# A change to a kernel

A Trainium2 kernel in raw Bass. Each change is traced through the code before it is run; then its result is given, and at the end why.

## The inputs

From the reference program:

~~~python
kernel_name = 'mk_lm_tower_d1_tok_ids512_r4_a87ce0'
~~~

The reference program's inputs, by name, type and shape:

~~~text
x: int32 [16, 128]
L0_tok_emb_2: float32 [25000, 128]
L0_tok_emb_3: float32 [25000, 128]
L0_tok_emb_4: float32 [25000, 128]
L0_tok_proj_w: float32 [128, 384]
L0_tok_proj_b: float32 [128]
L0_attn_Wq: float32 [128, 128]
L0_attn_bq: float32 [128]
L0_attn_Wk: float32 [128, 128]
L0_attn_bk: float32 [128]
L0_attn_Wv: float32 [128, 128]
L0_attn_bv: float32 [128]
L0_attn_Wo: float32 [128, 128]
L0_attn_bo: float32 [128]
L0_ffn_gate_weight: float32 [1, 128, 8]
L0_ffn_experts: float32 [8, 128, 128]
~~~

## The kernel

This version passes the check below. Parts that the changes do not touch are left out, as marked.

~~~python
from contextlib import ExitStack
import concourse.bass as bass
from concourse import mybir
F32 = mybir.dt.float32
BF16 = mybir.dt.bfloat16
F16 = mybir.dt.float16
I32 = mybir.dt.int32
U32 = mybir.dt.uint32
ALU = mybir.AluOpType
ACT = mybir.ActivationFunctionType
AX = mybir.AxisListType
P = 128
T, S, D = 16, 128, 128
H = 8
HD = D // H
NG = 3
VOCAB = 25000
E = 8
CAP = S // E
SUPER = 4
TPS = 4
SPT = P // T
SPS = SPT * TPS
SINKHORN_ITERS = 8
LN_EPS = 1e-5
GATE_EPS = 1e-6
ROUND = float(3 * 2 ** 22)
# ... lines 28 to 41 stand in the diff
C_SIN = C_COS + T
C_ALL_OF_ROW = C_SIN + T
# ... lines 44 to 47 left out
class Chain:
    def __init__(self, eng, sem, per=0):
        self.eng, self.sem, self.per, self.n = eng, sem, per, 0
    def begin(self):
        self.n = 0
    def step(self, ins, k=0):
        self.n += 1
        ins.then_inc(self.sem, 1)
        self.eng.wait_ge(self.sem, k * self.per + self.n)
def wait_freed(eng, sem, count):
    if not (isinstance(count, int) and count == 0):
        eng.wait_ge(sem, count)
def lm_layer(nc, x_win, emb_2, emb_3, emb_4, weights, experts, bias_rows, consts, rope, pick, edge, out):
    with ExitStack() as ctx:
        def sb(name, shape, dt=F32):
            return ctx.enter_context(nc.sbuf_tensor(name, shape, dt))
        def sem(name):
            return ctx.enter_context(nc.semaphore(name))
        def halves(name, shape):
            return [sb(name + "_hi", shape, F16), sb(name + "_lo", shape, F16)]
        w_sb = sb("w_sb", [P, W_ALL])
        c_sb = sb("c_sb", [P, C_ALL])
        rope_h = sb("rope_h", [P, 2, T, 32], F16)
        pick_sb = sb("pick_sb", [P, 2, T * SPS], F16)
        edge_sb = sb("edge_sb", [P, NG, T])
        mean_of = sb("mean_of", [P, P], F16)
        later_bf = sb("later_bf", [P, P], BF16)
# ... lines 75 to 90 stand in the diff
        xnT = halves("xnT", [P, SPS, T])
        wq_rot = halves("wq_rot", [P, T, D])
        wk_rot = halves("wk_rot", [P, T, D])
        b_rot = sb("b_rot", [P, 2, T])
        b_rotT = halves("b_rotT", [P, D])
        QT = sb("QT", [P, 2, SPS, T], F16)
        KT = halves("KT", [P, SPS, T])
# ... lines 98 to 106 left out
        h2 = sb("h2", [P, TPS, D])
        x2 = sb("x2", [P, TPS, D])
        x2T = halves("x2T", [P, T, S])
        stats = [sb(f"stats{n}", [P, TPS, 6]) for n in range(2)]
        mean = [sb(f"mean{n}", [P, TPS]) for n in range(2)]
        mdiff = [sb(f"mdiff{n}", [P, TPS]) for n in range(2)]
        var_eps = [sb(f"var_eps{n}", [P, TPS]) for n in range(2)]
        lnv = [sb(f"lnv{n}", [P, TPS]) for n in range(2)]
# ... lines 115 to 120 stand in the diff
        KA = sb("KA", [P, P])
        KAT = sb("KAT", [P, P])
# ... lines 123 to 141 left out
        onehotT = sb("onehotT", [P, T, S], F16)
# ... lines 143 to 146 left out
        bank = [ctx.enter_context(nc.psum_tensor(f"bank{n}", [P, 512], F32)) for n in range(8)]
        PV, HX, QB, KB, VB, SB, PB = (0, 1), 2, 3, 4, 5, 6, 7
        EMBT = (*PV, QB, KB)
        h2_dram = nc.dram_tensor("h2_scratch", (S * T, D), F32, kind="Internal").ap()
        x2_dram = nc.dram_tensor("x2_scratch", (S * T, D), F32, kind="Internal").ap()
        ident = c_sb[:, C_IDENT:C_IDENT + P]
        group = c_sb[:, C_GROUP:C_GROUP + 8]
# ... lines 154 to 161 stand in the diff
        w_hi, w_lo = sem("w_hi"), sem("w_lo")
# ... lines 163 to 176 stand in the diff
        scores_done, shifted, probs_ready = sem("scores_done"), sem("shifted"), sem("probs_ready")
# ... lines 178 to 185 stand in the diff
            sem(n) for n in ("logits_done", "ka_ready", "kaT_done", "kb_ready"))
        r_ready, colsum_done, c_ready, rowsum_done, sink_step = (
            sem(n) for n in ("r_ready", "colsum_done", "c_ready", "rowsum_done", "sink_step"))
        scaled_ready, rowsumB_done, top_step, m_ready, later_done = (
            sem(n) for n in ("scaled_ready", "rowsumB_done", "top_step", "m_ready", "later_done"))
        slot_ready, wg_ready, slotT_done, onehot_ready = (
            sem(n) for n in ("slot_ready", "wg_ready", "slotT_done", "onehot_ready"))
        xg_done, xg_hi, xg_lo, ohT_done, ohT_copied = (
            sem(n) for n in ("xg_done", "xg_hi", "xg_lo", "ohT_done", "ohT_copied"))
        yT_done, yT_copied, y_done, y_hi, y_lo, scat_done, res_ready = (
# ... lines 196 to 211 stand in the diff
            sp.dma_start(exp_sb[:, :, :], experts).then_inc(exp_in, 16)
            with sp.Fori(0, SUPER) as k:
                rows = bass.ds(k * (TPS * P), TPS * P)
# ... lines 215 to 220 stand in the diff
            sp.wait_ge(h2_stored, 16 * SUPER)
            sp.dma_start(h2s[:, :, :], h2_dram.rearrange("(s t) d -> s t d", t=T)).then_inc(h2s_in, 16)
            for c in range(NCH):
                sp.wait_ge(res_ready, c + 1)
                sp.dma_start(out[c * CHUNK:(c + 1) * CHUNK, :, :].rearrange("b s d -> s b d"),
                             res[:, c * CHUNK:(c + 1) * CHUNK, :]).then_inc(out_stored, 16)
            sp.wait_ge(out_stored, 16 * NCH)
        @block.gpsimd
        def _(pool):
            tables = (emb_2, emb_3, emb_4)
            def gather(k):
                for i in range(TPS):
                    if k > 0:
                        pool.wait_ge(embT_done, TPS * (k - 1) + i + 1)
# ... lines 235 to 238 left out
                    for n in range(NG):
# ... lines 240 to 243 left out
                            bass.IndirectOffsetOnAxis(ap=idx_all[:, tile, n:n + 1], axis=0),
                            bounds_check=VOCAB - 1, oob_is_err=False).then_inc(gathered[i], 16)
# ... lines 246 to 252 stand in the diff
            gather(0)
            pool.wait_ge(brow_in, 16)
# ... lines 255 to 263 left out
        def _(act):
            def guess_rstd(n, k):
                act.wait_ge(var_ready[n], k + 1)
# ... lines 267 to 283 stand in the diff
                act.activation(xnT[0][:, :, :], bank[HX][:, :].rearrange("p (s t) -> p s t", t=T),
                               ACT.Copy).then_inc(xnT_hi, 1)
            def take_q(k):
                act.wait_ge(q_done, k + 1)
                wait_freed(act, qx_v, k)
                act.activation(QT[:, 0, :, :].rearrange("p s t -> p t s"), bank[QB][:, :].rearrange("p (t s) -> p t s", t=T),
                               ACT.Copy).then_inc(q_hi, 1)
            def take_k(k):
                act.wait_ge(k_done, k + 1)
                wait_freed(act, scores_done, k)
                act.activation(KT[0][:, :, :].rearrange("p s t -> p t s"), bank[KB][:, :].rearrange("p (t s) -> p t s", t=T),
                               ACT.Copy).then_inc(k_hi, 1)
# ... lines 296 to 300 left out
            def take_v(k):
                act.wait_ge(v_done, k + 1)
                wait_freed(act, pv_done, k)
                act.activation(V1[0][:, :, :, 0:HD], bank[VB][:, :].rearrange("p (i g d) -> p i g d", i=TPS, d=HD),
                               ACT.Copy).then_inc(v_hi, 1)
            def exps(k):
                act.wait_ge(shifted, k + 1)
                act.activation(prob[:, :, :], prob[:, :, :], ACT.Exp, scale=1 / UP ** 2).then_inc(probs_ready, 1)
            def take_p(k):
                act.wait_ge(PT_done, k + 1)
                wait_freed(act, px_v, k)
                act.activation(PT[:, 0, :, :], bank[PB][:, :].rearrange("p (a t) -> p a t", t=T), ACT.Copy).then_inc(PT_hi, 1)
# ... lines 313 to 317 left out
            def copy_attnT(k):
                act.wait_ge(attnT_done, k + 1)
                act.activation(attnT[0][:, :, :], bank[SB][:, :].rearrange("p (i d) -> p i d", d=D),
                               ACT.Copy).then_inc(attnT_hi, 1)
            def copy_x2T(k):
                act.wait_ge(x2T_done, k + 1)
                dst = x2T[0][:, :, k * SPS:(k + 1) * SPS] if isinstance(k, int) else x2T[0][:, :, bass.ds(k * SPS, SPS)]
                act.activation(dst.rearrange("p t s -> p s t"), bank[VB][:, :].rearrange("p (s t) -> p s t", t=T),
# ... lines 326 to 357 stand in the diff
                take_p(k)
                if before:
                    copy_x2T(k - 1)
                mask_p(k)
                if a_next:
                    take_q(k + 1)
                    take_k(k + 1)
                    mask_q(k + 1)
# ... lines 366 to 378 stand in the diff
            act.wait_ge(exp_in, 16)
            act.activation(exp_h[0][:, :, :], exp_sb[:, :, :], ACT.Copy, scale=UP).then_inc(exp_hi, 1)
# ... lines 381 to 384 left out
            act.activation(x2s_h[0][:, :, :], x2s[:, :, :], ACT.Copy).then_inc(x2s_hi, 1)
            for step in range(NCH + 2):
                if step < NCH:
                    c = step
                    act.wait_ge(xg_done, c + 1)
                    if c >= 2:
# ... lines 391 to 396 stand in the diff
                    act.activation(yT[:, c % 2, :, :, :].rearrange("p b e j -> p e b j"),
                                   bank[3][:, :].rearrange("p (e b j) -> p e b j", b=CHUNK, e=E), ACT.Copy).then_inc(yT_copied, 1)
                if 2 <= step:
                    c = step - 2
# ... lines 401 to 407 stand in the diff
            def product(dst, w, x, start=True, stop=True):
# ... lines 409 to 418 stand in the diff
                rows, w0 = slice(32 * j, 32 * j + 32), (W_Q, W_K)[n]
                product(bank[4 + j][:, :], [w_h[part][rows, w0:w0 + D] for part in range(2)],
                        [rope_h[rows, part, :, :] for part in range(2)]).then_inc(rope_mm, 1)
            def turn(k, i):
                pe.wait_ge(gathered[i], (k + 1) * (16 * NG))
                if i < 2:
                    if not isinstance(k, int) or k > 1:
                        pe.wait_ge(attn_ready, k - 1)
                else:
                    wait_freed(pe, (q_lo, k_lo)[i - 2], k)
# ... lines 429 to 448 stand in the diff
            def rotated(n, b, w, done):
                for part in range(2):
                    pe.matmul(bank[b][:, :], b_rotT[part][:, :], pick_sb[:, n, :], start=(part == 0), stop=False)
                for t in range(T):
                    ins = product(bank[b][:, t * SPS:(t + 1) * SPS], [w[part][:, t, :] for part in range(2)],
                                  [xnT[part][:, :, t] for part in range(2)], start=False, stop=(t == T - 1))
                ins.then_inc(done, 1)
            def query_key(k):
                pe.wait_ge(xnT_hi, k + 1)
                pe.wait_ge(xnT_lo, k + 1)
                rotated(0, QB, wq_rot, q_done)
                rotated(1, KB, wk_rot, k_done)
            def value(k):
                wait_freed(pe, v_lo, k)
# ... lines 463 to 469 stand in the diff
                                  [w_h[part][:, W_V:W_V + D] for part in range(2)], start=False, stop=(i == TPS - 1))
                ins.then_inc(v_done, 1)
            def scores(k):
# ... lines 473 to 476 left out
                for s in range(SPS):
                    ins = product(bank[SB][:, s * T:(s + 1) * T],
                                  [Qx[:, part, s, :, :].rearrange("p g t -> p (g t)") for part in range(2)],
                                  [KT[part][:, s, :] for part in range(2)])
# ... lines 481 to 486 stand in the diff
                else:
                    pe.wait_ge(v_lo, k + 2)
                for i in range(TPS):
                    ins = pe.transpose(bank[VB][:, i * D:(i + 1) * D], x2[:, i, :], ident)
                ins.then_inc(x2T_done, 1)
            def transpose_prob(k):
                pe.wait_ge(probs_ready, k + 1)
                wait_freed(pe, h2_ready, k)
# ... lines 495 to 514 left out
            def project_out(k):
                pe.wait_ge(attnT_hi, k + 1)
                pe.wait_ge(attnT_lo, k + 1)
                for i in range(TPS):
                    ins = product(bank[PB][:, i * D:(i + 1) * D], [attnT[part][:, i, :] for part in range(2)],
                                  [w_h[part][:, W_O:W_O + D] for part in range(2)])
# ... lines 521 to 552 stand in the diff
                transpose_prob(k)
                if before:
                    transpose_x2(k - 1)
                if a_next:
                    query_key(k + 1)
                weigh_v(k)
                if a_next:
                    value(k + 1)
                transpose_attn(k)
                if emb_next:
                    for i in range(TPS):
# ... lines 564 to 571 stand in the diff
            with pe.Fori(1, SUPER - 2) as k:
                supertile(k, True, True, True)
# ... lines 574 to 576 left out
            pe.wait_ge(x2T_hi, SUPER)
            pe.wait_ge(x2T_lo, SUPER)
# ... lines 579 to 583 left out
            pe.transpose(bank[1][:, 0:P], KA[:, :], ident).then_inc(kaT_done, 1)
# ... lines 585 to 597 left out
            pe.transpose(bank[5][:, 0:P], slot[:, :], ident).then_inc(slotT_done, 1)
            pe.wait_ge(wg_ready, 1)
            pe.transpose(bank[6][:, 0:P], wgate[:, :], ident).then_inc(slotT_done, 1)
# ... lines 601 to 606 left out
            def gather(c):
# ... lines 608 to 618 left out
                if c >= 2:
                    pe.wait_ge(ohT_copied, c - 1)
# ... lines 621 to 623 left out
                ins.then_inc(ohT_done, 1)
            def apply_experts(c):
# ... lines 626 to 629 left out
                w = CHUNK * CAP
                for e in range(E):
                    ins = product(bank[3][:, e * w:(e + 1) * w], [exp_h[part][:, e, :] for part in range(2)],
                                  [xg[part][:, c % 2, e, :, :] for part in range(2)])
# ... lines 634 to 643 stand in the diff
                pe.wait_ge(y_hi, c + 1)
                pe.wait_ge(y_lo, c + 1)
                pe.wait_ge(ohT_copied, c + 1)
                if c >= 1:
                    pe.wait_ge(res_ready, c)
                for b in range(CHUNK):
                    for part in range(2):
                        ins = pe.matmul(bank[5][:, b * D:(b + 1) * D], onehotT[:, c * CHUNK + b, :],
                                        y[part][:, c % 2, b, :], start=(part == 0), stop=(part == 1))
                ins.then_inc(scat_done, 1)
            for step in range(NCH + 3):
                if step < NCH:
# ... lines 656 to 665 stand in the diff
            def mod_vocab(v):
                ids.step(dve.tensor_scalar(quot[:, :], v, 1.0 / VOCAB, 0.5 / VOCAB - 0.5, ALU.mult, ALU.add))
                ids.step(dve.tensor_scalar(quot[:, :], quot[:, :], ROUND, -ROUND, ALU.add, ALU.add))
                ids.step(dve.scalar_tensor_tensor(v, quot[:, :], -float(VOCAB), v, ALU.mult, ALU.add))
            def emit(n):
                dve.tensor_tensor(idx_all[:, :, n], gram[:, n, :], edge_sb[:, n, :], ALU.add).then_inc(idx_ready, 1)
            def shift_in(dst, prev, byte):
                ids.step(dve.scalar_tensor_tensor(dst, prev, 64.0, byte, ALU.mult, ALU.add))
            dve.wait_ge(x_in, 32)
# ... lines 675 to 687 left out
            setup.step(dve.memset(mean_of[:, :], 1.0 / P))
            for part, value in ((0, 1.0), (1, 0.0)):
                setup.step(dve.memset(V1[part][:, :, :, HD:HD + 1], value))
# ... lines 691 to 701 stand in the diff
                setup.step(dve.tensor_scalar(b_rot[:, n, :], c_sb[:, C_COS:C_COS + T],
                                             w_sb[:, W_BIAS + n:W_BIAS + n + 1], scale, ALU.mult, ALU.mult))
                setup.step(dve.tensor_scalar(rden[:, n, :], c_sb[:, C_SIN:C_SIN + T],
                                             w_sb[:, W_BIAS + 2 + n:W_BIAS + 3 + n], scale, ALU.mult, ALU.mult))
                ins = dve.tensor_tensor(b_rot[:, n, :], b_rot[:, n, :], rden[:, n, :], ALU.add)
            ins.then_inc(setup_done, 1)
            def ln_stats(n, k, src):
# ... lines 709 to 711 left out
            def ln_variance(n, k):
# ... lines 713 to 724 left out
                dve.tensor_tensor(var_eps[n][:, :], var_eps[n][:, :], mdiff[n][:, :], ALU.add).then_inc(var_ready[n], 1)
            def ln_refine(n, k):
                dve.wait_ge(rstd0_ready[n], k + 1)
                dve.scalar_tensor_tensor(nwt[n][:, :], rstd0[n][:, :], -0.5, rstd0[n][:, :], ALU.mult, ALU.mult)\
                    .then_inc(ln_step[n], 1)
                dve.wait_ge(ln_step[n], k * LN_STEPS + 4)
                dve.tensor_tensor(nwt[n][:, :], nwt[n][:, :], var_eps[n][:, :], ALU.mult).then_inc(ln_step[n], 1)
                dve.wait_ge(ln_step[n], k * LN_STEPS + 5)
                dve.scalar_tensor_tensor(rstd[n][:, :], nwt[n][:, :], 1.5, rstd0[n][:, :], ALU.add, ALU.mult)\
# ... lines 734 to 740 stand in the diff
            LN_STEPS = 6
# ... lines 742 to 751 stand in the diff
            def take_xnT(k):
                low(xnT[1][:, :, :], bank[HX][:, :].rearrange("p (s t) -> p s t", t=T), xnT[0][:, :, :], xnT_hi, k + 1, xnT_lo)
            def take_q(k):
                wait_freed(dve, qx_a, k)
                low(QT[:, 1, :, :].rearrange("p s t -> p t s"), bank[QB][:, :].rearrange("p (t s) -> p t s", t=T),
# ... lines 757 to 770 left out
            def shift(k):
                dve.wait_ge(scores_done, k + 1)
                sc = bank[SB][:, :].rearrange("p (s t) -> p s t", t=T)
                dve.tensor_reduce(smax[:, :], sc, AX.X, ALU.max).then_inc(max_done, 1)
                dve.wait_ge(max_done, k + 1)
                dve.tensor_tensor(prob[:, :, :], sc, smax[:, :].unsqueeze(2).to_broadcast([P, SPS, T]),
                                  ALU.subtract).then_inc(shifted, 1)
# ... lines 778 to 786 left out
            def normalise(k):
                dve.wait_ge(pv_done, k + 1)
                o = [bank[PV[n]][:, 0:2 * H * (HD + 1)].rearrange("p (a d) -> p a d", d=HD + 1) for n in range(2)]
                for n in range(2):
                    ins = dve.reciprocal(rden[:, n, :], o[n][:, :, HD])
                ins.then_inc(rden_done, 1)
                dve.wait_ge(rden_done, k + 1)
                for n in range(2):
                    ins = dve.tensor_tensor(attn[:, 2 * n:2 * n + 2, :].rearrange("p i (g d) -> p (i g) d", d=HD),
                                            o[n][:, :, 0:HD], rden[:, n, :].unsqueeze(2).to_broadcast([P, 2 * H, HD]),
                                            ALU.mult)
                ins.then_inc(attn_ready, 1)
# ... lines 799 to 801 left out
            def residual(k):
                dve.wait_ge(wo_done, k + 1)
                dve.wait_ge(hb_done, k + 1)
                wait_freed(dve, h2_stored, k * 16)
                wait_freed(dve, x2_stored, k * 16)
                src = hb[:, k * TPS:(k + 1) * TPS, :] if isinstance(k, int) else hb[:, bass.ds(k * TPS, TPS), :]
                dve.scalar_tensor_tensor(h2[:, :, :], bank[PB][:, :].rearrange("p (i d) -> p i d", d=D), 1 / UP ** 2, src,
                                         ALU.mult, ALU.add).then_inc(h2_ready, 1)
                dve.wait_ge(h2_ready, k + 1)
                ln_stats(1, k, h2)
            def take_rope(n, j):
                dve.wait_ge(rope_hi, 4 * n + j + 1)
                w = (wq_rot, wk_rot)[n]
                dve.scalar_tensor_tensor(w[1][:, :, 32 * j:32 * j + 32],
# ... lines 816 to 826 stand in the diff
            stats_h(0)
            ln_variance(0, 0)
            ln_refine(0, 0)
            ln_apply(0, 0, h, xn, xn_ready)
            take_xnT(0)
            take_q(0)
# ... lines 833 to 839 stand in the diff
            ln_refine(0, 1)
            ln_apply(0, 1, h, xn, xn_ready)
            def take_x2T(k):
                cols = slice(k * SPS, (k + 1) * SPS) if isinstance(k, int) else bass.ds(k * SPS, SPS)
                low(x2T[1][:, :, cols].rearrange("p t s -> p s t"), bank[VB][:, :].rearrange("p (s t) -> p s t", t=T),
                    x2T[0][:, :, cols].rearrange("p t s -> p s t"), x2T_hi, k + 1, x2T_lo)
            def supertile(k, before, a_next, emb_next):
# ... lines 847 to 852 left out
                if a_next:
                    take_q(k + 1)
                    mask_q(k + 1, range(MASKS_V))
                normalise(k)
                if a_next:
                    take_k(k + 1)
# ... lines 859 to 878 stand in the diff
            dve.wait_ge(exp_hi, 1)
            dve.scalar_tensor_tensor(exp_h[1][:, :, :].rearrange("p e d -> p (e d)"), exp_sb[:, :, :].rearrange("p e d -> p (e d)"),
                                     UP, exp_h[0][:, :, :].rearrange("p e d -> p (e d)"), ALU.mult,
                                     ALU.subtract).then_inc(exp_lo, 1)
            dve.tensor_copy(later_bf[:, :], c_sb[:, C_LATER:C_LATER + P])
            dve.tensor_copy(ident_h[:, :], ident).then_inc(split_done, 1)
# ... lines 885 to 889 left out
            dve.tensor_scalar(KA[:, :], bank[0][:, 0:P], 1 / UP, GATE_EPS, ALU.mult, ALU.max).then_inc(ka_ready, 1)
# ... lines 891 to 894 left out
            with dve.Fori(0, SINKHORN_ITERS - 1) as n:
# ... lines 896 to 898 left out
                dve.tensor_tensor(Cj[:, :], cinv16[:, :], row_of, ALU.mult).then_inc(c_ready, 1)
# ... lines 900 to 906 left out
            dve.tensor_scalar(scaled[:, :], all_of_row, cinv[:, 0:1], None, ALU.mult).then_inc(scaled_ready, 1)
# ... lines 908 to 919 left out
            dve.tensor_tensor(slot[:, :], pos[:, :], win[:, :], ALU.mult).then_inc(slot_ready, 1)
            dve.scalar_tensor_tensor(wgate[:, :], G[:, :], 1 / UP, win[:, :], ALU.mult, ALU.mult).then_inc(wg_ready, 1)
            dve.wait_ge(slotT_done, 1)
            tk.step(dve.tensor_copy(slotT[:, :], bank[5][:, 0:P]))
            def one_hot(c):
                n = CHUNK * E
                dve.tensor_tensor(onehot[:, c * CHUNK:(c + 1) * CHUNK, :, :].rearrange("p b e j -> p (b e) j"),
                                  slotT[:, c * n:(c + 1) * n].unsqueeze(2).to_broadcast([P, n, CAP]),
                                  slot_no.unsqueeze(1).to_broadcast([P, n, CAP]), ALU.is_equal).then_inc(onehot_ready, 1)
            one_hot(0)
            dve.wait_ge(slotT_done, 2)
            dve.tensor_reduce(gate_tok[:, :], bank[6][:, 0:P].rearrange("p (b e) -> p b e", e=E), AX.X,
                              ALU.add).then_inc(gate_ready, 1)
            for step in range(NCH + 3):
                if step + 1 < NCH:
                    one_hot(step + 1)
                if step < NCH:
                    c = step
                    dve.wait_ge(xg_done, c + 1)
                    if c >= 2:
# ... lines 940 to 952 stand in the diff
                    dve.wait_ge(scat_done, c + 1)
                    if c == 0:
                        dve.wait_ge(gate_ready, 1)
                        dve.wait_ge(h2s_in, 16)
                    for b in range(CHUNK):
                        row = c * CHUNK + b
# ... lines 959 to 961 left out
def _constants():
# ... lines 963 to 971 left out
    half = HD // 2
# ... lines 973 to 979 left out
    rope = np.zeros((P, T, 32), np.float32)
# ... lines 981 to 990 left out
    rope = np.stack([rope_hi, (rope - rope_hi).astype(np.float16)], 1)
# ... lines 992 to 1001 left out
    return c, rope, pick, edge
def kernel(x, L0_tok_emb_2, L0_tok_emb_3, L0_tok_emb_4, L0_tok_proj_w, L0_tok_proj_b, L0_attn_Wq, L0_attn_bq,
           L0_attn_Wk, L0_attn_bk, L0_attn_Wv, L0_attn_bv, L0_attn_Wo, L0_attn_bo, L0_ffn_gate_weight, L0_ffn_experts):
    import numpy as np
    import concourse.bacc as bacc
    from concourse.bass_utils import run_bass_kernel_spmd
    def swap_halves(b):
# ... lines 1009 to 1017 stand in the diff
    x_win = np.stack([padded[:, j:j + S].reshape(T, T, SPT).transpose(2, 0, 1).reshape(P, T) for j in range(WINDOW)], 1)
    arrays = {
# ... lines 1020 to 1026 stand in the diff
    nc = bacc.Bacc("TRN2", target_bir_lowering=False, num_devices=1)
    args = [nc.dram_tensor(n, a.shape, mybir.dt.from_np(a.dtype), kind="ExternalInput").ap() for n, a in arrays.items()]
# ... lines 1029 to 1031 left out
~~~

## The check

Each version is built for the chip and then run in the instruction-level simulator with its race detector on. The run must end, and the outputs must be finite and agree with the reference within bounds. A version can fail by a data race, a semaphore race, a deadlock, NaN or inf, wrong values, a read of memory that it has not written, or a refusal by the build. The simulator fills memory that was never written with NaN and refuses most reads of bytes that still belong to an earlier tile.

## Change 1, to the kernel above

~~~diff
--- before.py
+++ after.py
@@ -28,14 +28,15 @@
 NO_ROW = float(2 ** 20)
 UP = 64.0
 WINDOW = 4
-W_PROJ = 0
-W_V = W_PROJ + NG * D
+W_V = 0
 W_O = W_V + D
 W_Q = W_O + D
 W_K = W_Q + D
 W_GATE = W_K + D
-W_BIAS = W_GATE + E
-W_ALL = W_BIAS + 4
+W_SPLIT = W_GATE + E
+W_BIAS = W_SPLIT
+W_PROJ = W_BIAS + 5
+W_ALL = W_PROJ + NG * D
 C_IDENT = 0
 C_GROUP = C_IDENT + P
 C_COS = C_GROUP + 8
@@ -75,16 +76,17 @@
         ident_h = sb("ident_h", [P, P], F16)
         exp_sb = sb("exp_sb", [P, E, D])
         exp_h = halves("exp", [P, E, D])
-        brow = sb("brow", [P, 3, D])
-        brow_h = halves("brow2", [P, 3, D])
-        w_h = halves("w", [P, W_BIAS])
+        brow = sb("brow", [P, 2, D])
+        bv_h = halves("bv", [P, D])
+        w_h = halves("w", [P, W_SPLIT])
         xi = sb("xi", [P, WINDOW, T], I32)
         xf = sb("xf", [P, WINDOW, T])
         gram = sb("gram", [P, NG, T])
         quot = sb("quot", [P, T])
         idx_all = sb("idx_all", [P, T, NG], U32)
         emb = sb("emb", [P, TPS, NG, D])
-        embT = halves("embT", [P, TPS, NG * D])
+        embT = sb("embT", [P, TPS, NG * D])
+        hT = sb("hT", [P, TPS, P])
         h = sb("h", [P, TPS, D])
         hb = sb("hb", [P, T, D])
         xn = sb("xn", [P, TPS, D])
@@ -115,6 +117,7 @@
         rstd0 = [sb(f"rstd0{n}", [P, TPS]) for n in range(2)]
         nwt = [sb(f"nwt{n}", [P, TPS]) for n in range(2)]
         rstd = [sb(f"rstd{n}", [P, TPS]) for n in range(2)]
+        shift_by = [sb(f"shift_by{n}", [P, TPS]) for n in range(2)]
         x2s = sb("x2s", [P, T, D])
         x2s_h = halves("x2s2", [P, T, D])
         h2s = sb("h2s", [P, T, D])
@@ -154,8 +157,8 @@
         row_of = c_sb[:, C_ROW_OF:C_ROW_OF + T]
         all_of_row = c_sb[:, C_ALL_OF_ROW:C_ALL_OF_ROW + P]
         slot_no = c_sb[:, C_SLOT:C_SLOT + CAP]
-        x_in, c_in, w_in, rope_in, exp_in, brow_in, pick_in = (
-            sem(n) for n in ("x_in", "c_in", "w_in", "rope_in", "exp_in", "brow_in", "pick_in"))
+        x_in, c_in, w_in, proj_in, rope_in, exp_in, brow_in, pick_in = (
+            sem(n) for n in ("x_in", "c_in", "w_in", "proj_in", "rope_in", "exp_in", "brow_in", "pick_in"))
         ids_step, idx_ready = sem("ids_step"), sem("idx_ready")
         emb_cleared, pick_cleared = sem("emb_cleared"), sem("pick_cleared")
         gathered = [sem(f"gathered{n}") for n in range(TPS)]
@@ -163,14 +166,17 @@
         rope_mm, rope_hi, rope_lo, setup_step, setup_done, brotT_done, brotT_hi, brotT_lo = (
             sem(n) for n in ("rope_mm", "rope_hi", "rope_lo", "setup_step", "setup_done", "brotT_done", "brotT_hi",
                              "brotT_lo"))
-        embT_done, embT_hi, embT_lo, proj_done = (sem(n) for n in ("embT_done", "embT_hi", "embT_lo", "proj_done"))
+        embT_done, embT_copied, hT_done, hT_copied, h_done = (
+            sem(n) for n in ("embT_done", "embT_copied", "hT_done", "hT_copied", "h_done"))
         ln_step = [sem("ln1_step"), sem("ln2_step")]
         max_done, rden_done = sem("max_done"), sem("rden_done")
         h_ready, hb_done = sem("h_ready"), sem("hb_done")
         var_ready = [sem("var1_ready"), sem("var2_ready")]
         ln_log = [sem("ln1_log"), sem("ln2_log")]
         rstd0_ready = [sem("rstd1_guess"), sem("rstd2_guess")]
-        xn_ready, xnT_done, xnT_hi, xnT_lo = (sem(n) for n in ("xn_ready", "xnT_done", "xnT_hi", "xnT_lo"))
+        shift_ready = [sem("ln1_shift"), sem("ln2_shift")]
+        xn_ready, xn_ready_a, xnT_done, xnT_hi, xnT_lo = (
+            sem(n) for n in ("xn_ready", "xn_ready_a", "xnT_done", "xnT_hi", "xnT_lo"))
         q_done, k_done, v_done = sem("q_done"), sem("k_done"), sem("v_done")
         q_hi, k_hi, v_hi, q_lo, k_lo, v_lo = (sem(n) for n in ("q_hi", "k_hi", "v_hi", "q_lo", "k_lo", "v_lo"))
         qx_v, qx_a = sem("qx_v"), sem("qx_a")
@@ -178,8 +184,8 @@
         PT_done, PT_hi, PT_lo, px_v, px_a = (sem(n) for n in ("PT_done", "PT_hi", "PT_lo", "px_v", "px_a"))
         pv_done, attn_ready, attnT_done, attnT_hi, attnT_lo = (
             sem(n) for n in ("pv_done", "attn_ready", "attnT_done", "attnT_hi", "attnT_lo"))
-        wo_done, h2_ready, x2_ready, x2T_done, x2T_hi, x2T_lo = (
-            sem(n) for n in ("wo_done", "h2_ready", "x2_ready", "x2T_done", "x2T_hi", "x2T_lo"))
+        wo_done, h2_ready, x2_ready, x2_ready_a, x2T_done, x2T_hi, x2T_lo = (
+            sem(n) for n in ("wo_done", "h2_ready", "x2_ready", "x2_ready_a", "x2T_done", "x2T_hi", "x2T_lo"))
         h2_stored, x2_stored, h2s_in, x2s_in = (sem(n) for n in ("h2_stored", "x2_stored", "h2s_in", "x2s_in"))
         x2s_hi, x2s_lo, exp_hi, exp_lo = (sem(n) for n in ("x2s_hi", "x2s_lo", "exp_hi", "exp_lo"))
         logits_done, ka_ready, kaT_done, kb_ready = (
@@ -196,16 +202,19 @@
             sem(n) for n in ("yT_done", "yT_copied", "y_done", "y_hi", "y_lo", "scat_done", "res_ready"))
         gate_ready, split_done, out_stored = sem("gate_ready"), sem("split_done"), sem("out_stored")
         MASKS_V = 6
+        LN_TILES_V = 2
         CHUNK = 4
         NCH = T // CHUNK
+        Y_BANK = (4, 2)
         block = ctx.enter_context(nc.Block())
         @block.sync
         def _(sp):
             sp.dma_start(xi[:, :, :], x_win).then_inc(x_in, 16)
             sp.dma_start(edge_sb[:, :, :], edge).then_inc(x_in, 16)
-            sp.dma_start(w_sb[:, :], weights).then_inc(w_in, 16)
+            sp.dma_start(w_sb[:, 0:W_PROJ], weights[:, 0:W_PROJ]).then_inc(w_in, 16)
             sp.dma_start(rope_h[:, :, :, :], rope).then_inc(rope_in, 16)
             sp.dma_start(c_sb[:, :], consts).then_inc(c_in, 16)
+            sp.dma_start(w_sb[:, W_PROJ:W_ALL], weights[:, W_PROJ:W_ALL]).then_inc(proj_in, 16)
             sp.dma_start(brow[:, :, :], bias_rows.partition_broadcast(P)).then_inc(brow_in, 16)
             sp.wait_ge(pick_cleared, 1)
             sp.dma_start(pick_sb[0:2 * T, :, :], pick.rearrange("p n t s -> p n (t s)")).then_inc(pick_in, 16)
@@ -215,6 +224,7 @@
                 sp.wait_ge(h2_ready, k + 1)
                 sp.dma_start(h2_dram[rows, :].rearrange("(i p) d -> p i d", p=P), h2[:, :, :]).then_inc(h2_stored, 16)
                 sp.wait_ge(x2_ready, k + 1)
+                sp.wait_ge(x2_ready_a, k + 1)
                 sp.dma_start(x2_dram[rows, :].rearrange("(i p) d -> p i d", p=P), x2[:, :, :]).then_inc(x2_stored, 16)
             sp.wait_ge(x2_stored, 16 * SUPER)
             sp.dma_start(x2s[:, :, :], x2_dram.rearrange("(s t) d -> s t d", t=T)).then_inc(x2s_in, 16)
@@ -246,7 +256,7 @@
             def add_bo(k):
                 pool.wait_ge(h_ready, k + 1)
                 pool.tensor_tensor(hb[:, k * TPS:(k + 1) * TPS, :], h[:, :, :],
-                                   brow[:, 2:3, :].to_broadcast([P, TPS, D]), ALU.add).then_inc(hb_done, 1)
+                                   brow[:, 1:2, :].to_broadcast([P, TPS, D]), ALU.add).then_inc(hb_done, 1)
             pool.memset(emb[:, 0, :, :], 0.0).then_inc(emb_cleared, 1)
             pool.wait_ge(emb_cleared, 1)
             pool.memset(pick_sb[:, :, :], 0.0).then_inc(pick_cleared, 1)
@@ -267,17 +277,30 @@
                 act.activation(lnv[n][:, :], var_eps[n][:, :], ACT.Ln).then_inc(ln_log[n], 1)
                 act.wait_ge(ln_log[n], k + 1)
                 act.activation(rstd0[n][:, :], lnv[n][:, :], ACT.Exp, scale=-0.5).then_inc(rstd0_ready[n], 1)
-            def embed(k, tiles):
-                for i in tiles:
+            def embed(k):
+                for i in range(TPS):
                     act.wait_ge(embT_done, k * TPS + i + 1)
                     if not (isinstance(k, int) and k == 0):
-                        act.wait_ge(proj_done, (k - 1) * TPS + i + 1)
-                    act.activation(embT[0][:, i, :], bank[EMBT[i]][:, 0:NG * D], ACT.Copy).then_inc(embT_hi, 1)
+                        act.wait_ge(hT_done, k)
+                    act.activation(embT[:, i, :], bank[EMBT[i]][:, 0:NG * D], ACT.Copy).then_inc(embT_copied, 1)
+                act.wait_ge(hT_done, k + 1)
+                act.activation(hT[:, :, :], bank[HX][:, :].rearrange("p (i c) -> p i c", i=TPS), ACT.Identity,
+                               bias=w_sb[:, W_BIAS + 4:W_BIAS + 5]).then_inc(hT_copied, 1)
             def copy_h(k):
-                act.wait_ge(proj_done, TPS * (k + 1))
+                act.wait_ge(h_done, k + 1)
                 wait_freed(act, hb_done, k)
-                act.activation(h[:, :, :], bank[HX][:, :].rearrange("p (i d) -> p i d", d=D), ACT.Copy,
-                               scale=1 / UP).then_inc(h_ready, 1)
+                act.activation(h[:, :, :], bank[HX][:, :].rearrange("p (i d) -> p i d", d=D), ACT.Copy).then_inc(h_ready, 1)
+            def normalise(n, k, src, dst, ready):
+                act.wait_ge(shift_ready[n], k + 1)
+                for i in range(LN_TILES_V, TPS):
+                    ins = act.activation(dst[:, i, :], src[:, i, :], ACT.Identity, bias=shift_by[n][:, i:i + 1],
+                                         scale=rstd[n][:, i:i + 1])
+                ins.then_inc(ready, 1)
+            def normalise_h(k):
+                normalise(0, k, h, xn, xn_ready_a)
+            def normalise_h2(k):
+                wait_freed(act, x2_stored, k * 16)
+                normalise(1, k, h2, x2, x2_ready_a)
             def copy_xnT(k):
                 act.wait_ge(xnT_done, k + 1)
                 wait_freed(act, v_done, k)
@@ -326,32 +349,33 @@
                                ACT.Copy).then_inc(x2T_hi, 1)
             act.preload_act_table_set("natural_log_exp_and_others")
             act.wait_ge(w_in, 16)
-            act.activation(w_h[0][:, :], w_sb[:, 0:W_BIAS], ACT.Copy, scale=UP).then_inc(w_hi, 1)
+            act.activation(w_h[0][:, :], w_sb[:, 0:W_SPLIT], ACT.Copy, scale=UP).then_inc(w_hi, 1)
             act.wait_ge(brow_in, 16)
-            act.activation(brow_h[0][:, :, :], brow[:, :, :], ACT.Copy, scale=UP).then_inc(w_hi, 1)
+            act.activation(bv_h[0][:, :], brow[:, 0, :], ACT.Copy, scale=UP).then_inc(w_hi, 1)
             def take_rope(n, j):
                 act.wait_ge(rope_mm, 4 * n + j + 1)
                 act.activation((wq_rot, wk_rot)[n][0][:, :, 32 * j:32 * j + 32],
                                bank[4 + j][:, :].rearrange("p (t c) -> p t c", c=32), ACT.Copy,
                                scale=HD ** -0.5 if n == 0 else 1.0).then_inc(rope_hi, 1)
-            for j in range(4):
-                take_rope(0, j)
-            for i in range(TPS):
-                take_rope(1, i)
-                embed(0, [i])
+            for n in range(2):
+                for j in range(4):
+                    take_rope(n, j)
             act.wait_ge(brotT_done, 1)
             act.activation(b_rotT[0][0:2 * T, :], bank[VB][0:2 * T, 0:D], ACT.Copy).then_inc(brotT_hi, 1)
+            embed(0)
             copy_h(0)
             guess_rstd(0, 0)
+            normalise_h(0)
             copy_xnT(0)
             take_q(0)
             take_k(0)
             mask_q(0)
             take_v(0)
-            embed(1, range(TPS))
+            embed(1)
             copy_h(1)
             exps(0)
             guess_rstd(0, 1)
+            normalise_h(1)
             def supertile(k, before, a_next, emb_next):
                 if a_next:
                     copy_xnT(k + 1)
@@ -366,13 +390,17 @@
                     take_v(k + 1)
                 copy_attnT(k)
                 if emb_next:
-                    embed(k + 2, range(TPS))
-                    copy_h(k + 2)
+                    embed(k + 2)
                 guess_rstd(1, k)
                 if emb_next:
+                    copy_h(k + 2)
+                normalise_h2(k)
+                if emb_next:
                     guess_rstd(0, k + 2)
                 if a_next:
                     exps(k + 1)
+                if emb_next:
+                    normalise_h(k + 2)
             supertile(0, False, True, True)
             with act.Fori(1, SUPER - 2) as k:
                 supertile(k, True, True, True)
@@ -391,6 +419,10 @@
                         act.wait_ge(yT_done, c - 1)
                     act.activation(xg[0][:, c % 2, :, :, :].rearrange("p e b j -> p b e j"),
                                    bank[0][:, :].rearrange("p (b e j) -> p b e j", b=CHUNK, e=E), ACT.Copy).then_inc(xg_hi, 1)
+                    act.wait_ge(ohT_done, c + 1)
+                    act.activation(onehotT[:, c * CHUNK:(c + 1) * CHUNK, :],
+                                   bank[6 + c % 2][:, 0:256].bitcast(F16).rearrange("p (b s) -> p b s", b=CHUNK),
+                                   ACT.Copy).then_inc(ohT_copied, 1)
                 if 1 <= step <= NCH:
                     c = step - 1
                     act.wait_ge(yT_done, c + 1)
@@ -401,7 +433,7 @@
                     act.wait_ge(y_done, c + 1)
                     if c >= 2:
                         act.wait_ge(scat_done, c - 1)
-                    act.activation(y[0][:, c % 2, :, :], bank[4][:, :].rearrange("p (b d) -> p b d", b=CHUNK),
+                    act.activation(y[0][:, c % 2, :, :], bank[Y_BANK[c % 2]][:, :].rearrange("p (b d) -> p b d", b=CHUNK),
                                    ACT.Copy).then_inc(y_hi, 1)
         @block.tensor
         def _(pe):
@@ -409,10 +441,6 @@
                 pe.matmul(dst, w[0], x[0], start=start, stop=False)
                 pe.matmul(dst, w[0], x[1], start=False, stop=False)
                 return pe.matmul(dst, w[1], x[0], start=False, stop=stop)
-            def bias(dst, n):
-                for part in range(2):
-                    pe.matmul(dst, mean_of[:, :], brow_h[part][:, n:n + 1, :].to_broadcast([P, TPS, D]),
-                              start=(part == 0), stop=False)
             def rope(n, j):
                 if n == 1:
                     pe.wait_ge(rope_lo, j + 1)
@@ -429,20 +457,21 @@
                 for n in range(NG):
                     ins = pe.transpose(bank[EMBT[i]][:, n * D:(n + 1) * D], emb[:, i, n, :], ident)
                 ins.then_inc(embT_done, 1)
-            def project(k, i):
-                if i == 0:
-                    wait_freed(pe, xnT_lo, k)
-                    bias(bank[HX][:, :], 0)
-                pe.wait_ge(embT_hi, k * TPS + i + 1)
-                pe.wait_ge(embT_lo, k * TPS + i + 1)
+            def project(k):
+                wait_freed(pe, xnT_lo, k)
+                pe.wait_ge(embT_copied, (k + 1) * TPS)
                 for n in range(NG):
-                    ins = product(bank[HX][:, i * D:(i + 1) * D],
-                                  [embT[part][:, i, n * D:(n + 1) * D] for part in range(2)],
-                                  [w_h[part][:, W_PROJ + n * D:W_PROJ + (n + 1) * D] for part in range(2)],
-                                  start=False, stop=(i == TPS - 1 and n == NG - 1))
-                ins.then_inc(proj_done, 1)
+                    ins = pe.matmul(bank[HX][:, :], w_sb[:, W_PROJ + n * D:W_PROJ + (n + 1) * D],
+                                    embT[:, :, n * D:(n + 1) * D], start=(n == 0), stop=(n == NG - 1))
+                ins.then_inc(hT_done, 1)
+            def transpose_h(k):
+                pe.wait_ge(hT_copied, k + 1)
+                for i in range(TPS):
+                    ins = pe.transpose(bank[HX][:, i * P:(i + 1) * P], hT[:, i, :], ident)
+                ins.then_inc(h_done, 1)
             def transpose_xn(k):
                 pe.wait_ge(xn_ready, k + 1)
+                pe.wait_ge(xn_ready_a, k + 1)
                 for i in range(TPS):
                     ins = pe.transpose(bank[HX][:, i * D:(i + 1) * D], xn[:, i, :], ident)
                 ins.then_inc(xnT_done, 1)
@@ -463,7 +492,9 @@
                 if not isinstance(k, int) or k > 1:
                     pe.wait_ge(x2T_hi, k - 1)
                     pe.wait_ge(x2T_lo, k - 1)
-                bias(bank[VB][:, :], 1)
+                for part in range(2):
+                    pe.matmul(bank[VB][:, :], mean_of[:, :], bv_h[part][:, :].unsqueeze(1).to_broadcast([P, TPS, D]),
+                              start=(part == 0), stop=False)
                 for i in range(TPS):
                     ins = product(bank[VB][:, i * D:(i + 1) * D],
                                   [xnT[part][:, i * SPT:(i + 1) * SPT, :].rearrange("p s t -> p (s t)") for part in range(2)],
@@ -481,6 +512,7 @@
                 ins.then_inc(scores_done, 1)
             def transpose_x2(k):
                 pe.wait_ge(x2_ready, k + 1)
+                pe.wait_ge(x2_ready_a, k + 1)
                 if isinstance(k, int) and k == SUPER - 1:
                     pe.wait_ge(x2T_hi, k)
                     pe.wait_ge(x2T_lo, k)
@@ -521,32 +553,30 @@
                 ins.then_inc(wo_done, 1)
             pe.wait_ge(w_lo, 1)
             pe.wait_ge(rope_in, 16)
-            for j in range(4):
-                rope(0, j)
+            for n in range(2):
+                for j in range(4):
+                    rope(n, j)
             pe.wait_ge(c_in, 16)
-            pe.wait_ge(w_lo, 2)
-            for i in range(TPS):
-                rope(1, i)
-                if i == TPS - 1:
-                    pe.wait_ge(rope_lo, 5)
-                turn(0, i)
-                if i > 0:
-                    project(0, i - 1)
             pe.wait_ge(setup_done, 1)
             pe.wait_ge(rope_lo, 6)
             pe.transpose(bank[VB][0:2 * T, 0:D], b_rot[:, :, :].rearrange("p n t -> p (n t)"), ident).then_inc(brotT_done, 1)
-            project(0, TPS - 1)
+            for i in range(TPS):
+                turn(0, i)
+            pe.wait_ge(proj_in, 16)
+            project(0)
+            transpose_h(0)
             transpose_xn(0)
             pe.wait_ge(rope_lo, 8)
             pe.wait_ge(brotT_lo, 1)
+            pe.wait_ge(w_lo, 2)
             pe.wait_ge(pick_in, 16)
             query_key(0)
             value(0)
             for i in range(TPS):
                 turn(1, i)
             scores(0)
-            for i in range(TPS):
-                project(1, i)
+            project(1)
+            transpose_h(1)
             def supertile(k, before, a_next, emb_next):
                 if a_next:
                     transpose_xn(k + 1)
@@ -564,8 +594,8 @@
                         turn(k + 2, i)
                 project_out(k)
                 if emb_next:
-                    for i in range(TPS):
-                        project(k + 2, i)
+                    project(k + 2)
+                    transpose_h(k + 2)
                 if a_next:
                     scores(k + 1)
             supertile(0, False, True, True)
@@ -634,10 +664,10 @@
                 ins.then_inc(yT_done, 1)
             def turn_y(c):
                 pe.wait_ge(yT_copied, c + 1)
-                if c >= 1:
-                    pe.wait_ge(y_lo, c)
+                if c >= 2:
+                    pe.wait_ge(y_lo, c - 1)
                 for b in range(CHUNK):
-                    ins = pe.transpose(bank[4][:, b * P:(b + 1) * P],
+                    ins = pe.transpose(bank[Y_BANK[c % 2]][:, b * P:(b + 1) * P],
                                        yT[:, c % 2, b, :, :].rearrange("p e j -> p (e j)"), ident)
                 ins.then_inc(y_done, 1)
             def scatter(c):
@@ -656,10 +686,10 @@
                     gather(step)
                 if 1 <= step <= NCH:
                     apply_experts(step - 1)
+                if 2 <= step <= NCH + 1:
+                    turn_y(step - 2)
                 if 3 <= step:
                     scatter(step - 3)
-                if 2 <= step <= NCH + 1:
-                    turn_y(step - 2)
         @block.vector
         def _(dve):
             ids = Chain(dve, ids_step)
@@ -691,11 +721,11 @@
                 setup.step(dve.memset(b_rotT[part][:, :], 0.0))
             dve.wait_ge(w_in, 16)
             dve.wait_ge(w_hi, 1)
-            dve.scalar_tensor_tensor(w_h[1][:, :], w_sb[:, 0:W_BIAS], UP, w_h[0][:, :], ALU.mult,
+            dve.scalar_tensor_tensor(w_h[1][:, :], w_sb[:, 0:W_SPLIT], UP, w_h[0][:, :], ALU.mult,
                                      ALU.subtract).then_inc(w_lo, 1)
             dve.wait_ge(brow_in, 16)
             dve.wait_ge(w_hi, 2)
-            dve.scalar_tensor_tensor(brow_h[1][:, :, :], brow[:, :, :], UP, brow_h[0][:, :, :], ALU.mult,
+            dve.scalar_tensor_tensor(bv_h[1][:, :], brow[:, 0, :], UP, bv_h[0][:, :], ALU.mult,
                                      ALU.subtract).then_inc(w_lo, 1)
             dve.wait_ge(c_in, 16)
             for n, scale in ((0, UP * HD ** -0.5), (1, UP)):
@@ -734,7 +764,9 @@
                     .then_inc(ln_step[n], 1)
             def ln_apply(n, k, src, dst, ready):
                 dve.wait_ge(ln_step[n], k * LN_STEPS + 6)
-                for i in range(TPS):
+                dve.scalar_tensor_tensor(shift_by[n][:, :], mean[n][:, :], -1.0, rstd[n][:, :], ALU.mult, ALU.mult)\
+                    .then_inc(shift_ready[n], 1)
+                for i in range(LN_TILES_V):
                     ins = dve.tensor_scalar(dst[:, i, :], src[:, i, :], mean[n][:, i:i + 1], rstd[n][:, i:i + 1],
                                             ALU.subtract, ALU.mult)
                 ins.then_inc(ready, 1)
@@ -742,10 +774,6 @@
             def low(dst, src, hi, hi_ready, count, ready):
                 dve.wait_ge(hi_ready, count)
                 dve.tensor_tensor(dst, src, hi, ALU.subtract).then_inc(ready, 1)
-            def embed(k, tiles):
-                for i in tiles:
-                    low(embT[1][:, i, :], bank[EMBT[i]][:, 0:NG * D], embT[0][:, i, :], embT_hi,
-                        k * TPS + i + 1, embT_lo)
             def stats_h(k):
                 dve.wait_ge(h_ready, k + 1)
                 ln_stats(0, k, h)
@@ -816,11 +844,9 @@
                                          bank[4 + j][:, :].rearrange("p (t c) -> p t c", c=32),
                                          HD ** -0.5 if n == 0 else 1.0,
                                          w[0][:, :, 32 * j:32 * j + 32], ALU.mult, ALU.subtract).then_inc(rope_lo, 1)
-            for j in range(4):
-                take_rope(0, j)
-            for i in range(TPS):
-                take_rope(1, i)
-                embed(0, [i])
+            for n in range(2):
+                for j in range(4):
+                    take_rope(n, j)
             dve.wait_ge(brotT_hi, 1)
             dve.tensor_tensor(b_rotT[1][0:2 * T, :], bank[VB][0:2 * T, 0:D], b_rotT[0][0:2 * T, :],
                               ALU.subtract).then_inc(brotT_lo, 1)
@@ -833,7 +859,6 @@
             mask_q(0, range(MASKS_V))
             take_k(0)
             take_v(0)
-            embed(1, range(TPS))
             shift(0)
             stats_h(1)
             ln_variance(0, 1)
@@ -859,20 +884,18 @@
                 take_attnT(k)
                 if a_next:
                     take_v(k + 1)
-                if emb_next:
-                    embed(k + 2, range(TPS))
                 residual(k)
                 ln_variance(1, k)
+                ln_refine(1, k)
+                ln_apply(1, k, h2, x2, x2_ready)
                 if emb_next:
                     stats_h(k + 2)
                     ln_variance(0, k + 2)
-                ln_refine(1, k)
+                if a_next:
+                    shift(k + 1)
                 if emb_next:
                     ln_refine(0, k + 2)
                     ln_apply(0, k + 2, h, xn, xn_ready)
-                if a_next:
-                    shift(k + 1)
-                ln_apply(1, k, h2, x2, x2_ready)
             supertile(0, False, True, True)
             with dve.Fori(1, SUPER - 2) as k:
                 supertile(k, True, True, True)
@@ -940,13 +963,9 @@
                         dve.wait_ge(yT_done, c - 1)
                     dve.tensor_copy(xg[1][:, c % 2, :, :, :].rearrange("p e b j -> p b e j"),
                                     bank[1][:, :].rearrange("p (b e j) -> p b e j", b=CHUNK, e=E)).then_inc(xg_lo, 1)
-                    dve.wait_ge(ohT_done, c + 1)
-                    dve.tensor_copy(onehotT[:, c * CHUNK:(c + 1) * CHUNK, :],
-                                    bank[6 + c % 2][:, 0:256].bitcast(F16).rearrange("p (b s) -> p b s", b=CHUNK))\
-                        .then_inc(ohT_copied, 1)
                 if 2 <= step <= NCH + 1:
                     c = step - 2
-                    low(y[1][:, c % 2, :, :], bank[4][:, :].rearrange("p (b d) -> p b d", b=CHUNK),
+                    low(y[1][:, c % 2, :, :], bank[Y_BANK[c % 2]][:, :].rearrange("p (b d) -> p b d", b=CHUNK),
                         y[0][:, c % 2, :, :], y_hi, c + 1, y_lo)
                 if 3 <= step:
                     c = step - 3
@@ -1009,9 +1028,11 @@
         return np.asarray(b).reshape(H, 2, HD // 2)[:, ::-1].reshape(D)
     proj = np.asarray(L0_tok_proj_w).reshape(D, NG, D).transpose(2, 1, 0).reshape(D, NG * D)
     weights = np.concatenate([
-        proj, np.asarray(L0_attn_Wv).T, np.asarray(L0_attn_Wo).T, np.asarray(L0_attn_Wq), np.asarray(L0_attn_Wk),
+        np.asarray(L0_attn_Wv).T, np.asarray(L0_attn_Wo).T, np.asarray(L0_attn_Wq), np.asarray(L0_attn_Wk),
         np.asarray(L0_ffn_gate_weight)[0],
-        np.stack([np.asarray(L0_attn_bq), np.asarray(L0_attn_bk), swap_halves(L0_attn_bq), swap_halves(L0_attn_bk)], 1),
+        np.stack([np.asarray(L0_attn_bq), np.asarray(L0_attn_bk), swap_halves(L0_attn_bq), swap_halves(L0_attn_bk),
+                  np.asarray(L0_tok_proj_b)], 1),
+        proj,
     ], axis=1)
     consts, rope, pick, edge = _constants()
     padded = np.pad(np.asarray(x), ((0, 0), (2, 1)))
@@ -1020,7 +1041,7 @@
         "x_win": x_win, "emb_2": np.asarray(L0_tok_emb_2), "emb_3": np.asarray(L0_tok_emb_3),
         "emb_4": np.asarray(L0_tok_emb_4), "weights": weights,
         "experts": np.asarray(L0_ffn_experts).transpose(1, 0, 2),
-        "bias_rows": np.stack([np.asarray(L0_tok_proj_b), np.asarray(L0_attn_bv), np.asarray(L0_attn_bo)]),
+        "bias_rows": np.stack([np.asarray(L0_attn_bv), np.asarray(L0_attn_bo)]),
         "consts": consts, "rope": rope, "pick": pick, "edge": edge,
     }
     arrays = {n: np.ascontiguousarray(a) for n, a in arrays.items()}
~~~

### Trace

1. Hunks in order.
- Constants: `W_V=0, W_O=128, W_Q=256, W_K=384, W_GATE=512, W_SPLIT=W_BIAS=520, W_PROJ=525, W_ALL=909`.
- SBUF: `brow` has 2 rows; `bv_h`, fp32 `embT`, `hT` and `shift_by` are new; `w_h` shrinks.
- Semaphores: `proj_in, embT_copied, hT_done, hT_copied, h_done, shift_ready, xn_ready_a, x2_ready_a`.
- Sync: the weight load is split; the `x2` store also waits on `x2_ready_a`.
- Pool: `add_bo` reads row 1.
- ACT: new `embed`, `copy_h`, `normalise`; prologue and supertile reordered; the `onehotT` copy moves here; `Y_BANK=(4,2)`.
- PE: fp32 `project`, `transpose_h`, inlined V bias, prologue reordered, `turn_y` before `scatter`.
- DVE: `embed` removed; `ln_apply` covers tiles 0 and 1; supertile reordered.
- Host: weights and bias rows repacked.

2. Values and legality.
- The host packs 4×128 + 8 + 5 + 384 = 909 columns, and `proj_b` is column 524 = `W_BIAS + 4`.
- `proj[d, n*D+o]` is the stationary operand and `embT[:, :, n*D:(n+1)*D]` the 512-column moving operand. Bank 2 gets `[o, (i,token)]`, one bank, `start=(n == 0)`. The per-partition bias is therefore per output channel.
- `transpose_h` restores token-major layout. Nothing was scaled by `UP`, so dropping `1/UP` is right.
- `x*rstd + (-mean*rstd)` equals the DVE form.
- `pe.wait_ge(proj_in, 16)` precedes `project(0)`, and `w_lo, 2` now precedes `value(0)`, the reader of `bv_h`.

3. Prologue, PE. The order is `rope(0,0..3)`, `rope(1,0..3)` into banks 4 to 7, the `b_rot` transpose into bank 5 after `rope_lo>=6`, then `turn(0,0..3)` into banks 0, 1, 3, 4.
- `rope(1,j)` waits `rope_lo>=j+1`; the DVE read itself follows `rope_hi`.
- The removed `pe.wait_ge(rope_lo, 5)` guarded bank 4 for `turn(0,3)`; the earlier wait for 6 covers it.
- No cycle: PE needs `setup_done` and DVE's ropes, which need only `rope_hi`; ACT does all eight ropes before it waits on `brotT_done`.

4. Bank 2 (HX) chain for k: `project` (after `xnT_lo>=k`) → `hT_done` → ACT copy to `hT` → `hT_copied` → `transpose_h` → `h_done` → `copy_h` → `h_ready` → DVE statistics → `xn_ready`, `xn_ready_a` → `transpose_xn`. Each link is a semaphore on the producing instruction. The rewrite of `hT` at k+1 waits `hT_done>=k+2`, raised by a matmul behind `transpose_h(k)`; the Trainium skill, TensorE: Matmul & The Clock Gate, states that matmuls complete in program order. `embT` is rewritten only after `hT_done>=k`.

5. Is `h` overwritten by `copy_h(k+1)` while ACT's `normalise_h(k)` still reads it? `h_done>=k+2` comes after `transpose_xn(k)` on PE, which waited `xn_ready_a>=k+1`. That wait closes it, for DVE's read as well through `xn_ready`. For `xn`: `normalise_h(k+1)` needs `shift_ready[0]`, which follows `h_ready>=k+2`, hence follows `transpose_xn(k)`.

6. Removed DVE `embed`: were the embedding banks protected through it? Writers after ACT's `embT` copies: `query_key(k)` into banks 3 and 4 and `weigh_v` into banks 0 and 1 follow `project`, which waited `embT_copied>=(k+1)*4`. For `turn(1,2)`, `turn(1,3)`: `q_lo>=1`, `k_lo>=1` stand. For `turn(1,0)`: `project(0)` came earlier on PE. These hold.

7. LN2 on ACT: `normalise_h2(k)` reads `h2` tiles 2 and 3 and writes `x2` tiles 2 and 3.
- Read of `h2`: `shift_ready[1]>=k+1` follows `h2_ready`.
- Next write of `h2` in `residual(k+1)`: it waits `x2_stored>=16(k+1)`, and the store waited `x2_ready_a>=k+1`. Closed.
- Write of `x2` against `transpose_x2(k-1)`: that transpose precedes `project_out(k)` on PE, whose `wo_done` gates `residual(k)`.
- `shift_by[1]`, `rstd[1]` rewrites at k+1 lie behind the same `residual(k+1)` wait; for n=0 they lie behind `h_ready`, as in step 5.

8. Cycles in supertile 0. ACT: `embed(2)` needs `project(2)`, which needs only ACT's four copies and `xnT_lo>=2`. `guess_rstd(1,0)` needs `residual(0)`: `wo_done>=1`, issued before `project(2)`. `copy_h(2)` needs `h_done>=3` and `hb_done>=2`. `normalise_h2(0)` needs `ln_apply(1,0)`, now ahead of `stats_h(2)`. `guess_rstd(0,2)` needs `ln_variance(0,2)`; `shift(1)` needs `scores(1)` behind `transpose_h(2)`; `exps(1)` follows; `ln_refine(0,2)` is served; `normalise_h(2)` ends it. No cycle among printed lines. The Pool's call order (lines 255 to 263) is left out.

9. Tail, PE order per step: `gather(step)`, `apply_experts(step-1)`, `turn_y(step-2)`, `scatter(step-3)`. Bank use: c=0,2 → bank 4; c=1,3 → bank 2.
- `turn_y(2)` waits `y_lo>=1`, `turn_y(3)` waits `y_lo>=2`; `y_lo` follows `y_hi`, so both readers are done.
- Bank 2's last earlier reader in the printed lines is `take_xnT(3)`, behind `value(3)`.
- `onehotT` on ACT: banks 6/7 are reused under `ohT_copied>=c-1`, which keeps its count. The operand is an fp16 PSUM read into SBUF, which the Trainium skill, PSUM — Partial Sum Buffer, allows for ScalarE at element alignment.
- No cycle: at step 3, `turn_y(1)` needs `yT_copied>=2` from ACT's step 2, whose later wait `y_done>=1` was raised at PE's step 2.

10. Does the swap expose `y`? ACT writes `y[0][:, c%2]` after `scat_done>=c-1`. DVE writes `y[1][:, c%2]` after `y_hi>=c+1`, which inherits that wait. For c=2: `scatter(0)` runs at PE step 3, before `turn_y(2)` at step 4. Ordered.

11. Does the swap expose `yT`? ACT's copy into `yT[:, c%2]` shows only `act.wait_ge(yT_done, c + 1)`. For c=2, `apply_experts(2)` is at step 3 and `turn_y(0)`, the reader of slot 0, at step 2. PE order covers it.

12. Did moving the `onehotT` copy off DVE drop an order? DVE's `dve.wait_ge(ohT_done, c + 1)` goes with it. `one_hot(step+1)` writes a fresh slice `c*CHUNK:(c+1)*CHUNK`, so nothing is reused. Bank 6 also holds the `wgate` transpose, read by DVE's `tensor_reduce` (`gate_ready`) after `one_hot(0)`. PE's first write of bank 6 in `gather(0)` has its waits in lines 608 to 618, which are left out; the change does not alter that write or that read, and ACT's read follows `ohT_done>=1`. If only `onehot_ready>=1` gated that write, the base would race already. `res_ready` and `scatter` keep their waits.

13. The remaining neighbour on DVE: `shift_by` is written after `ln_step>=k*6+6`, so `mean` and `rstd` are complete; the following `tensor_scalar` instructions do not read it. The write of `x2` tiles 0 and 1 follows the `x2_stored` wait in `residual(k)`. Space: `embT` is 6 KiB as before, `hT` adds 2 KiB, `w_h` loses 1.5 KiB, the bias rows lose 1.5 KiB.

14. Weighing. No unordered access, miscount or cycle appears in the printed lines. The riskiest new access is ACT's read of `h2` and write of `x2` in `normalise_h2`, closed by `sp.wait_ge(x2_ready_a, k + 1)` together with the `x2_stored` wait in `residual`. Residual risk lies in the omitted lines and in the build's treatment of the fp32 matmul. The forecast is a pass.

Verdict before the run: it passes the check (chance of passing: 72 in 100).

### Result

The version passed the check.

## Why change 1 passed

A near version failed with a data race:

~~~text
PsumBankConflict: PSUM bank conflict (core 0): Activation READ(bank2) and the earlier PE WRITE(bank2) both use PSUM bank 2, partitions 0-31, and nothing orders them: the earlier instruction is PE instruction #43 and engine Activation is only synchronized with PE instructions through #40.
Prior Instruction I-637 :  PE Matmult out=[dt.float32@bank2_set+256:[[512, 128], [1, 256]]] in=[dt.float32@embT_set+1024:[[1536, 128], [384, 2], [1, 128]], dt.float32@w_sb_set+781:[[909, 128], [1, 128]]] start_tensor_calc=False stop_tensor_calc=True tile_size=(128, 128) tile_position=(0, 0)  update:S[hT_done]++1
[cut]
~~~

From that version to this one:

~~~diff
--- before.py
+++ after.py
@@ -282,11 +282,9 @@
                     act.wait_ge(embT_done, k * TPS + i + 1)
                     if not (isinstance(k, int) and k == 0):
-                        act.wait_ge(hT_done, (k - 1) * 2 + i // 2 + 1)
+                        act.wait_ge(hT_done, k)
                     act.activation(embT[:, i, :], bank[EMBT[i]][:, 0:NG * D], ACT.Copy).then_inc(embT_copied, 1)
-                for half in range(2):
-                    act.wait_ge(hT_done, 2 * k + half + 1)
-                    act.activation(hT[:, 2 * half:2 * half + 2, :],
-                                   bank[HX][:, 2 * half * P:(2 * half + 2) * P].rearrange("p (i c) -> p i c", i=2),
-                                   ACT.Identity, bias=w_sb[:, W_BIAS + 4:W_BIAS + 5]).then_inc(hT_copied, 1)
+                act.wait_ge(hT_done, k + 1)
+                act.activation(hT[:, :, :], bank[HX][:, :].rearrange("p (i c) -> p i c", i=TPS), ACT.Identity,
+                               bias=w_sb[:, W_BIAS + 4:W_BIAS + 5]).then_inc(hT_copied, 1)
             def copy_h(k):
                 act.wait_ge(h_done, k + 1)
@@ -462,17 +460,13 @@
             def project(k):
                 wait_freed(pe, xnT_lo, k)
-                for half in range(2):
-                    tiles = slice(2 * half, 2 * half + 2)
-                    pe.wait_ge(embT_copied, k * TPS + 2 * half + 2)
-                    for n in range(NG):
-                        ins = pe.matmul(bank[HX][:, 2 * half * P:(2 * half + 2) * P],
-                                        w_sb[:, W_PROJ + n * D:W_PROJ + (n + 1) * D], embT[:, tiles, n * D:(n + 1) * D],
-                                        start=(n == 0), stop=(n == NG - 1))
-                    ins.then_inc(hT_done, 1)
+                pe.wait_ge(embT_copied, (k + 1) * TPS)
+                for n in range(NG):
+                    ins = pe.matmul(bank[HX][:, :], w_sb[:, W_PROJ + n * D:W_PROJ + (n + 1) * D],
+                                    embT[:, :, n * D:(n + 1) * D], start=(n == 0), stop=(n == NG - 1))
+                ins.then_inc(hT_done, 1)
             def transpose_h(k):
-                for half in range(2):
-                    pe.wait_ge(hT_copied, 2 * k + half + 1)
-                    for i in range(2 * half, 2 * half + 2):
-                        ins = pe.transpose(bank[HX][:, i * P:(i + 1) * P], hT[:, i, :], ident)
+                pe.wait_ge(hT_copied, k + 1)
+                for i in range(TPS):
+                    ins = pe.transpose(bank[HX][:, i * P:(i + 1) * P], hT[:, i, :], ident)
                 ins.then_inc(h_done, 1)
             def transpose_xn(k):
~~~

The exposed place is PSUM bank 2 (`HX`), which the change passes between PE and ScalarE for `project` and `transpose_h`. The deciding rule comes from the Trainium skill, PSUM — Partial Sum Buffer: two engines on one bank and quadrant collide even on disjoint columns, so the guard goes by bank. The message applies the same rule.

Here `project` writes all 512 columns in three matmuls and raises `hT_done` once, on the last. `act.wait_ge(hT_done, k + 1)` holds ScalarE's single read until then. `pe.wait_ge(hT_copied, k + 1)` keeps `transpose_h` out until that read ends.

The near version split the bank into halves and raised `hT_done` per half. I-637 is the last matmul of the second half: output offset 256, `embT` offset 1024 = 2×384 + 256, `w_sb` offset 781 = 525 + 256. ScalarE was synchronized through PE #40 and I-637 is #43, which fits the three matmuls of that half. The read is cut from the message, but the count fixes it: 24 rope matmuls, the `b_rot` transpose and 12 `turn` transposes make 37, so #40 ends the first half of `project(0)`, and the read is the first-half `hT` copy after `act.wait_ge(hT_done, 2 * k + half + 1)`. That version's `transpose_h` could likewise write half 0 while ScalarE read half 1 (read from the code; the message does not report it). The simulator pass settles nothing about the chip.

The trace in hindsight. Step 4 decided it: its bank 2 chain holds the `hT_done` and `hT_copied` waits, though it never says that the handover must cover the whole bank. Step 14 ranked `normalise_h2` as riskiest; the near run failed on bank 2.

Step 8 says that `project(2)` needs only the four copies and `xnT_lo>=2`; it also stands behind `project_out(0)` on PE, which waits `attnT_hi` and `attnT_lo`. No cycle follows, since `copy_attnT(0)` precedes `embed(2)` on ScalarE.

Step 9 has an order reversed: "`take_xnT(3)`, behind `value(3)`". That read comes first, since `query_key(3)` waits `xnT_lo>=4` ahead of `value(3)`. Its "last earlier reader" claim left the left-out lines open, and step 6 (`weigh_v` banks), step 8 (Pool order) and step 12 (waits before the bank 6 write, argued from the base) rested on them.

The pass settles, for the build and the simulator, the doubts about the omitted lines and the fp32 matmul.

To carry over. When a change hands a PSUM bank between TensorE and another engine, check that the reader's wait covers every matmul writing that bank and quadrant, and that the next write waits for every read. Column halves of one bank with a semaphore count per half are not independent.
